# Fused two-block attention (gated attention with folded batch norm, then layer-norm attention) as one hand-synchronised five-engine program

A Trainium2 kernel in raw Bass, reviewed for correctness before it was run.

## The reference

~~~python
import numpy as np
import jax
import jax.numpy as jnp
def _softmax(x, axis=-1):
    return jax.nn.softmax(x, axis=axis)
def _gelu(x):
    return jax.nn.gelu(x, approximate=True)
def _silu(x):
    return jax.nn.silu(x)
def _sigmoid(x):
    return jax.nn.sigmoid(x)
def _layernorm(x, axis=-1, eps=1e-05):
    m = jnp.mean(x, axis=axis, keepdims=True)
    v = jnp.var(x, axis=axis, keepdims=True)
    return (x - m) / jnp.sqrt(v + eps)
def _scatter_add(tgt, idx, src, axis=0):
    return tgt.at[idx].add(src)
def _segment_sum(src, seg, n):
    return jax.ops.segment_sum(src, seg, n)
kernel_name = 'mk_conv_seq_d2_conv_nhwc512_r4_f7cdb4'
def setup_inputs(seed: int=0):
    np.random.seed(seed)
    _w = jnp.asarray
    def _rec_inputs():
        import jax
        import jax.numpy as jnp
        _gk = jax.random.key(seed)
        x = 7.22e-05 + 1 * jax.random.normal(jax.random.fold_in(_gk, 1), (4, 16, 16, 128), jnp.float32)
        return x
    x = _rec_inputs()
    def _L0_conv_setup():
        import jax, jax.numpy as jnp
        import numpy as np
        B, H, W, C = (4, 16, 16, 128)
        EPS = 0.001
        key = jax.random.key(seed)
        ks = jax.random.split(key, 16)
        c8, c2 = (C // 8, C // 2)
        sc = lambda fan_in: 1.0 / np.sqrt(fan_in)
        inp = {'x': jax.random.normal(ks[0], (B, H, W, C), dtype=jnp.float32), 'wf': jax.random.normal(ks[1], (C, c8), dtype=jnp.float32) * sc(C), 'bf': jnp.zeros((c8,), jnp.float32), 'wg': jax.random.normal(ks[2], (C, c8), dtype=jnp.float32) * sc(C), 'bg': jnp.zeros((c8,), jnp.float32), 'wh': jax.random.normal(ks[3], (C, c2), dtype=jnp.float32) * sc(C), 'bh': jnp.zeros((c2,), jnp.float32), 'wo': jax.random.normal(ks[4], (c2, C), dtype=jnp.float32) * sc(c2), 'bo': jnp.zeros((C,), jnp.float32), 'gamma': jax.random.normal(ks[5], (1,), dtype=jnp.float32) * 0.05, 'wc': jax.random.normal(ks[6], (2 * C, C), dtype=jnp.float32) * sc(2 * C), 'bc': jnp.zeros((C,), jnp.float32), 'bn_scale': jnp.ones((C,), jnp.float32), 'bn_bias': jnp.zeros((C,), jnp.float32), 'bn_mean': jnp.zeros((C,), jnp.float32), 'bn_var': jnp.ones((C,), jnp.float32)}
        return inp
    _L0_conv_all = _L0_conv_setup()
    _L0_conv_in = {k: v for k, v in _L0_conv_all.items() if k in ('wf', 'bf', 'wg', 'bg', 'wh', 'bh', 'wo', 'bo', 'gamma', 'wc', 'bc', 'bn_scale', 'bn_bias', 'bn_mean', 'bn_var')}
    del _L0_conv_all
    def _L1_conv_setup():
        import jax, jax.numpy as jnp
        import numpy as np
        B, H, W, C = (4, 16, 16, 128)
        LN_EPS = 0.001
        key = jax.random.key(seed)
        ks = jax.random.split(key, 10)
        s = 1.0 / np.sqrt(C)
        return {'x': jax.random.normal(ks[0], (B, H, W, C), dtype=jnp.float32), 'ln_g': jnp.ones((C,), jnp.float32), 'ln_b': jnp.zeros((C,), jnp.float32), 'Wq': jax.random.normal(ks[1], (C, C), jnp.float32) * s, 'bq': jnp.zeros((C,), jnp.float32), 'Wk': jax.random.normal(ks[2], (C, C), jnp.float32) * s, 'bk': jnp.zeros((C,), jnp.float32), 'Wv': jax.random.normal(ks[3], (C, C), jnp.float32) * s, 'bv': jnp.zeros((C,), jnp.float32), 'Wp': jax.random.normal(ks[4], (C, C), jnp.float32) * s, 'bp': jnp.zeros((C,), jnp.float32)}
    _L1_conv_all = _L1_conv_setup()
    _L1_conv_in = {k: v for k, v in _L1_conv_all.items() if k in ('ln_g', 'ln_b', 'Wq', 'bq', 'Wk', 'bk', 'Wv', 'bv', 'Wp', 'bp')}
    del _L1_conv_all
    return {'x': x, 'L0_conv_wf': _L0_conv_in['wf'], 'L0_conv_bf': _L0_conv_in['bf'], 'L0_conv_wg': _L0_conv_in['wg'], 'L0_conv_bg': _L0_conv_in['bg'], 'L0_conv_wh': _L0_conv_in['wh'], 'L0_conv_bh': _L0_conv_in['bh'], 'L0_conv_wo': _L0_conv_in['wo'], 'L0_conv_bo': _L0_conv_in['bo'], 'L0_conv_gamma': _L0_conv_in['gamma'], 'L0_conv_wc': _L0_conv_in['wc'], 'L0_conv_bc': _L0_conv_in['bc'], 'L0_conv_bn_scale': _L0_conv_in['bn_scale'], 'L0_conv_bn_bias': _L0_conv_in['bn_bias'], 'L0_conv_bn_mean': _L0_conv_in['bn_mean'], 'L0_conv_bn_var': _L0_conv_in['bn_var'], 'L1_conv_ln_g': _L1_conv_in['ln_g'], 'L1_conv_ln_b': _L1_conv_in['ln_b'], 'L1_conv_Wq': _L1_conv_in['Wq'], 'L1_conv_bq': _L1_conv_in['bq'], 'L1_conv_Wk': _L1_conv_in['Wk'], 'L1_conv_bk': _L1_conv_in['bk'], 'L1_conv_Wv': _L1_conv_in['Wv'], 'L1_conv_bv': _L1_conv_in['bv'], 'L1_conv_Wp': _L1_conv_in['Wp'], 'L1_conv_bp': _L1_conv_in['bp']}
def reference(x, L0_conv_wf, L0_conv_bf, L0_conv_wg, L0_conv_bg, L0_conv_wh, L0_conv_bh, L0_conv_wo, L0_conv_bo, L0_conv_gamma, L0_conv_wc, L0_conv_bc, L0_conv_bn_scale, L0_conv_bn_bias, L0_conv_bn_mean, L0_conv_bn_var, L1_conv_ln_g, L1_conv_ln_b, L1_conv_Wq, L1_conv_bq, L1_conv_Wk, L1_conv_bk, L1_conv_Wv, L1_conv_bv, L1_conv_Wp, L1_conv_bp):
    import jax
    import jax.numpy as jnp
    def _L0_conv_ref(x, wf, bf, wg, bg, wh, bh, wo, bo, gamma, wc, bc, bn_scale, bn_bias, bn_mean, bn_var):
        import jax, jax.numpy as jnp
        import numpy as np
        B, H, W, C = (4, 16, 16, 128)
        EPS = 0.001
        b, h, w, c = x.shape
        n = h * w
        xf = x.reshape(b, n, c)
        f = xf @ wf + bf
        g = xf @ wg + bg
        hv = xf @ wh + bh
        s = jnp.einsum('bnd,bmd->bnm', g, f)
        beta = jax.nn.softmax(s, axis=-1)
        o = jnp.einsum('bnm,bmd->bnd', beta, hv)
        o = o @ wo + bo
        att = gamma * o + xf
        cat = jnp.concatenate([att, xf], axis=-1)
        y = cat @ wc + bc
        y = (y - bn_mean) * (bn_scale / jnp.sqrt(bn_var + EPS)) + bn_bias
        y = jax.nn.relu(y)
        return y.reshape(b, h, w, c)
    def _L1_conv_ref(x, ln_g, ln_b, Wq, bq, Wk, bk, Wv, bv, Wp, bp):
        import jax, jax.numpy as jnp
        import numpy as np
        B, H, W, C = (4, 16, 16, 128)
        LN_EPS = 0.001
        b, h_, w_, c = x.shape
        n = h_ * w_
        mu = jnp.mean(x, axis=-1, keepdims=True)
        var = jnp.var(x, axis=-1, keepdims=True)
        hn = (x - mu) * jax.lax.rsqrt(var + LN_EPS) * ln_g + ln_b
        hf = hn.reshape(b, n, c)
        q = hf @ Wq + bq
        k = hf @ Wk + bk
        v = hf @ Wv + bv
        scale = 1.0 / jnp.sqrt(jnp.asarray(c, x.dtype))
        scores = jnp.einsum('bqc,bkc->bqk', q, k) * scale
        attn = jax.nn.softmax(scores, axis=-1)
        o = jnp.einsum('bqk,bkc->bqc', attn, v)
        o = o @ Wp + bp
        return x + o.reshape(b, h_, w_, c)
    def _gn(v, G=32, eps=1e-05):
        B_, H_, W_, C_ = v.shape
        g = v.reshape(B_, H_, W_, G, C_ // G)
        m = jnp.mean(g, axis=(1, 2, 4), keepdims=True)
        s = jnp.var(g, axis=(1, 2, 4), keepdims=True)
        return ((g - m) / jnp.sqrt(s + eps)).reshape(v.shape)
    def _ln_c(v, eps=1e-06):
        m = jnp.mean(v, axis=-1, keepdims=True)
        s = jnp.var(v, axis=-1, keepdims=True)
        return (v - m) / jnp.sqrt(s + eps)
    def _ln_t(v, eps=1e-05):
        m = jnp.mean(v, axis=-1, keepdims=True)
        s = jnp.var(v, axis=-1, keepdims=True)
        return (v - m) / jnp.sqrt(s + eps)
    def _to_tokens(v):
        B_, H_, W_, C_ = v.shape
        return v.reshape(B_, H_ * W_, C_)
    def _from_tokens(t, like):
        return t.reshape(like.shape)
    x = _L0_conv_ref(x, L0_conv_wf, L0_conv_bf, L0_conv_wg, L0_conv_bg, L0_conv_wh, L0_conv_bh, L0_conv_wo, L0_conv_bo, L0_conv_gamma, L0_conv_wc, L0_conv_bc, L0_conv_bn_scale, L0_conv_bn_bias, L0_conv_bn_mean, L0_conv_bn_var)
    x = _L1_conv_ref(x, L1_conv_ln_g, L1_conv_ln_b, L1_conv_Wq, L1_conv_bq, L1_conv_Wk, L1_conv_bk, L1_conv_Wv, L1_conv_bv, L1_conv_Wp, L1_conv_bp)
    return x
_drawn_inputs = setup_inputs
def setup_inputs(seed=0):
    import zlib
    import numpy as np
    out = dict(_drawn_inputs(seed))
    spreads = {'L0_conv_bf': (0.0, 2.0),
     'L0_conv_bg': (0.0, 0.8),
     'L0_conv_bh': (0.0, 0.8),
     'L0_conv_bo': (0.0, 2.0),
     'L0_conv_bc': (0.0, 0.1),
     'L0_conv_bn_scale': (1.0, 0.2),
     'L0_conv_bn_bias': (0.0, 0.1),
     'L0_conv_bn_mean': (0.0, 0.1),
     'L0_conv_bn_var': (1.0, 0.2),
     'L1_conv_ln_g': (1.0, 0.2),
     'L1_conv_ln_b': (0.0, 0.1),
     'L1_conv_bq': (0.0, 0.431),
     'L1_conv_bk': (0.0, 2.0),
     'L1_conv_bv': (0.0, 0.1),
     'L1_conv_bp': (0.0, 0.1)}
    factors = {'L0_conv_wf': 4.028, 'L0_conv_wg': 4.104, 'L0_conv_wh': 3.891, 'L0_conv_wo': 3.969}
    for name, (base, spread) in spreads.items():
        noise = np.random.default_rng([zlib.crc32(name.encode()), seed]).standard_normal(out[name].shape)
        drawn = base * np.exp(spread * noise) if base else spread * noise
        out[name] = jnp.asarray(drawn.astype(out[name].dtype))
    for name, factor in factors.items():
        out[name] = (out[name] * factor).astype(out[name].dtype)
    return out
~~~

## The kernel

A first version; none has passed the check yet.

The kernel runs both attention blocks for all four images in one program, with explicit per-engine step orders and semaphores. Weight products, batch-norm scale and shift, and the output biases are folded on chip, so each attention needs one value projection and one mix. A column of ones in the values yields the softmax denominators. Work of successive images is interleaved, and PSUM evacuation is split between ScalarE and VectorE so that TensorE stays busy.

~~~python
from contextlib import ExitStack
import concourse.bass as bass
from concourse import mybir
F32 = mybir.dt.float32
ALU = mybir.AluOpType
ACT = mybir.ActivationFunctionType
AX_X = mybir.AxisListType.X
P = 128
IMAGES = 4
TOKENS = 256
TILES = TOKENS // P
C = 128
CK = C // 8
CV = C // 2
BLOCK = 32
VW = C + 2
ATTENTIONS = 2 * IMAGES
BN_EPS = 1e-3
LN_EPS = 1e-3
SCORE_SCALE = float(C) ** -0.5
X0, FG_W, COLS = 0, IMAGES * TOKENS, IMAGES * TOKENS + 2 * BLOCK
COL_NAMES = ["bf", "bg", "gamma", "bh", "bo", "ln_g", "ln_b", "bq", "bk", "bv"]
FIRST_W = COLS + len(COL_NAMES)
FOLD0 = ["wc_top", "wc_bottom", "wo_t", "wh_t", "identity"]
FOLD1 = ["wv_t", "wp", "wq", "wk"]
ROWS = ["bn_var", "bn_scale", "bc", "bn_mean", "bn_bias", "bp"]
PE_ORDER = """FG0 FOLD0 X0 S0 S1 X1 FOLD1 T0 X2 S2 M0 T1 X3 S3 M1 T2 H0 M2 T3 Q0 H1 V4 M3 S4 Q1 H2
              V5 T4 S5 Q2 H3 V6 M4 T5 S6 Q3 V7 M5 T6 S7 M6 T7 M7""".split()
ACT_ORDER = """FG0 FOLD0 V0 E0 E1 V1 FOLD1 P0 V2 E2 P1 V3 E3 P2 P3 Q0 V4 E4 Q1
               V5 P4 E5 Q2 V6 P5 E6 Q3 V7 P6 E7 P7""".split()
DVE_ORDER = """FG0 FOLD0 W0 N0 N1 W1 FOLD1 P0 W2 N2 O0 P1 W3 N3 O1 P2 L0 O2 P3 L1 H0 K0 O3 N4 L2 H1 K1
               P4 N5 L3 H2 K2 O4 P5 N6 H3 K3 O5 P6 N7 O6 P7 O7""".split()
def attention_blocks(nc, first, fold0, fold1, rows, out):
    with ExitStack() as ctx:
        def sb(name, shape):
            return ctx.enter_context(nc.sbuf_tensor(name, shape, F32))
        def bank(name):
            return ctx.enter_context(nc.psum_tensor(name, [P, 512], F32))
        def sem(name):
            return ctx.enter_context(nc.semaphore(name))
        first_sb = sb("first_sb", [P, FIRST_W])
        fold0_sb = sb("fold0_sb", [P, len(FOLD0) * C])
        fold1_sb = sb("fold1_sb", [P, len(FOLD1) * C])
        rows_sb = sb("rows_sb", [P, len(ROWS) * C])
        bn_a = sb("bn_a", [P, C])
        minus_half = sb("minus_half", [P, C])
        var_eps = sb("var_eps", [P, C])
        top_a = sb("top_a", [P, C])
        both = sb("both", [P, C])
        wo_top = sb("wo_top", [CV, C])
        w1w2 = sb("w1w2", [P, 2 * C])
        shift = sb("shift", [P, C])
        const0 = sb("const0", [P, TILES, C])
        wvp = sb("wvp", [P, C])
        const1 = sb("const1", [P, TILES, C])
        f_all = sb("f_all", [P, TOKENS])
        g_all = sb("g_all", [P, TOKENS])
        values = sb("values", [P, ATTENTIONS, TILES, VW])
        xw2 = sb("xw2", [P, IMAGES, TILES, C])
        neg_max = sb("neg_max", [P, ATTENTIONS, TILES])
        probs = sb("probs", [P, ATTENTIONS, TILES, TOKENS])
        probs_t = sb("probs_t", [P, ATTENTIONS, TILES, TOKENS])
        inv_sum = sb("inv_sum", [P, ATTENTIONS, TILES])
        pre = sb("pre", [P, IMAGES, TILES, C])
        y = sb("y", [P, IMAGES, TILES, C])
        y_const = sb("y_const", [P, IMAGES, TILES, C])
        stats = sb("stats", [P, IMAGES, TILES, 6])
        mean_var = sb("mean_var", [P, IMAGES, TILES, 2])
        ln_var = sb("ln_var", [P, IMAGES, TILES])
        rstd = sb("rstd", [P, IMAGES, TILES])
        normed = sb("normed", [P, IMAGES, TILES, C])
        h_t = sb("h_t", [P, IMAGES, TOKENS])
        q_t = sb("q_t", [P, IMAGES, TOKENS])
        bq_s = sb("bq_s", [P, 1])
        k_t = sb("k_t", [P, IMAGES, TOKENS])
        result = sb("result", [P, IMAGES, TILES, C])
        score_bank = [bank(f"score_bank{i}") for i in range(2)]
        turn_bank = [bank(f"turn_bank{i}") for i in range(2)]
        mix_bank = [bank(f"mix_bank{i}") for i in range(2)]
        value_bank = bank("value_bank")
        proj_bank = bank("proj_bank")
        def block_of(tile, names, name):
            i = names.index(name)
            return tile[:, i * C:(i + 1) * C]
        x_t = first_sb[:, X0:X0 + IMAGES * TOKENS]
        wf2 = first_sb[:, FG_W:FG_W + BLOCK]
        wg2 = first_sb[:, FG_W + BLOCK:FG_W + 2 * BLOCK]
        col = {n: first_sb[:, COLS + i:COLS + i + 1] for i, n in enumerate(COL_NAMES)}
        row = {n: block_of(rows_sb, ROWS, n) for n in ROWS}
        w = {n: block_of(fold0_sb, FOLD0, n) for n in FOLD0}
        w.update({n: block_of(fold1_sb, FOLD1, n) for n in FOLD1})
        identity = w["identity"]
        first_in, fold0_in, fold1_in, rows_in = (sem(n) for n in ("first_in", "fold0_in", "fold1_in", "rows_in"))
        half_set = sem("half_set")
        ones_set = sem("ones_set")
        fg_made = sem("fg_made")
        f_ready = sem("f_ready")
        g_ready = sem("g_ready")
        bq_scaled = sem("bq_scaled")
        eps_added = sem("eps_added")
        a_powered = sem("a_powered")
        a_ready = sem("a_ready")
        both_added = sem("both_added")
        shift_step = sem("shift_step")
        top_ready = sem("top_ready")
        w2_ready = sem("w2_ready")
        wo_top_made = sem("wo_top_made")
        w1_made = sem("w1_made")
        const0_made = sem("const0_made")
        w1_ready = sem("w1_ready")
        wo_top_ready = sem("wo_top_ready")
        const0_ready = sem("const0_ready")
        wvp_made = sem("wvp_made")
        wvp_ready = sem("wvp_ready")
        const1_made = sem("const1_made")
        const1_ready = sem("const1_ready")
        scores_made = sem("scores_made")
        max_ready = sem("max_ready")
        probs_ready = sem("probs_ready")
        turned = sem("turned")
        turned0_ready = sem("turned0_ready")
        turned1_ready = sem("turned1_ready")
        xv_made = sem("xv_made")
        values_ready = sem("values_ready")
        xw2_ready = sem("xw2_ready")
        mixed = sem("mixed")
        inv_ready = sem("inv_ready")
        mix_read = sem("mix_read")
        relu_ready = sem("relu_ready")
        y_const_ready = sem("y_const_ready")
        stats_ready = sem("stats_ready")
        mean_ready = sem("mean_ready")
        ln_eps_added = sem("ln_eps_added")
        rstd_ready = sem("rstd_ready")
        normed_ready = sem("normed_ready")
        h_turned = sem("h_turned")
        h_ready = sem("h_ready")
        qk_made = sem("qk_made")
        q_ready = sem("q_ready")
        k_ready = sem("k_ready")
        stored = sem("stored")
        block = ctx.enter_context(nc.Block())
        @block.sync
        def _(sp):
            sp.dma_start(first_sb[:], first).then_inc(first_in, 16)
            sp.dma_start(fold1_sb[:], fold1).then_inc(fold1_in, 16)
            for b in range(IMAGES):
                sp.wait_ge(mix_read, TILES * (IMAGES + b + 1))
                sp.dma_start(out[b].rearrange("(t p) c -> p t c", p=P), result[:, b]).then_inc(stored, 16)
            sp.wait_ge(stored, 16 * IMAGES)
        def scores_of(j, t):
            return score_bank[j % 2][:, t * TOKENS:(t + 1) * TOKENS]
        def turn_of(j, t):
            return turn_bank[j % 2][:, t * TOKENS:(t + 1) * TOKENS]
        @block.gpsimd
        def _(pool):
            pool.memset(minus_half[:], -0.5).then_inc(half_set, 1)
            pool.memset(values[:, :, :, C:VW], 1.0).then_inc(ones_set, 1)
            pool.wait_ge(half_set, 1)
            pool.wait_ge(eps_added, 1)
            pool.tensor_tensor(out=bn_a[:], in0=var_eps[:], in1=minus_half[:], op=ALU.pow).then_inc(a_powered, 1)
            for b in range(IMAGES):
                pool.wait_ge(ln_eps_added, b + 1)
                pool.tensor_tensor(out=rstd[:, b], in0=ln_var[:, b], in1=minus_half[:, 0:TILES],
                                   op=ALU.pow).then_inc(rstd_ready, 1)
                if b == 0:
                    pool.wait_ge(const1_ready, TILES)
                pool.wait_ge(relu_ready, b + 1)
                pool.tensor_tensor(out=y_const[:, b], in0=y[:, b], in1=const1[:], op=ALU.add).then_inc(y_const_ready, 1)
        @block.scalar
        def _(act):
            act.dma_start(rows_sb[:], rows.to_broadcast([P, len(ROWS) * C])).then_inc(rows_in, 16)
            act.dma_start(fold0_sb[:], fold0).then_inc(fold0_in, 16)
            def take_g(_):
                act.wait_ge(first_in, 16)
                act.wait_ge(fg_made, 2)
                act.activation(g_all[:], proj_bank[:, TOKENS:2 * TOKENS], ACT.Identity,
                               bias=col["bg"]).then_inc(g_ready, 1)
            def take_folds(n):
                if n == 0:
                    act.wait_ge(wo_top_made, 1)
                    act.activation(wo_top[:], mix_bank[0][0:CV, 0:C], ACT.Copy).then_inc(wo_top_ready, 1)
                    act.wait_ge(w1_made, 1)
                    act.activation(w1w2[:, 0:C], mix_bank[0][:, C:2 * C], ACT.Copy).then_inc(w1_ready, 1)
                else:
                    act.wait_ge(wvp_made, 1)
                    act.activation(wvp[:], mix_bank[1][:, 0:C], ACT.Copy).then_inc(wvp_ready, 1)
            def exponentials(j):
                act.wait_ge(scores_made, TILES * (j + 1))
                act.wait_ge(max_ready, j + 1)
                for t in range(TILES):
                    act.activation(probs[:, j, t], scores_of(j, t), ACT.Exp,
                                   bias=neg_max[:, j, t:t + 1]).then_inc(probs_ready, 1)
            def take_values(j):
                act.wait_ge(xv_made, j + 1)
                act.wait_ge(ones_set, 1)
                span = 2 * C if j < IMAGES else C
                made = value_bank[:, 0:TILES * span].rearrange("p (t n) -> p t n", t=TILES)
                act.activation(values[:, j, :, 0:C], made[:, :, 0:C], ACT.Copy).then_inc(values_ready, 1)
            def take_turned(j):
                act.wait_ge(turned, TILES * (j + 1))
                act.activation(probs_t[:, j, 1], turn_of(j, 1), ACT.Copy).then_inc(turned1_ready, 1)
            def take_q(b):
                act.wait_ge(qk_made, 2 * b + 1)
                act.wait_ge(bq_scaled, 1)
                act.activation(q_t[:, b], proj_bank[:, 0:TOKENS], ACT.Identity, bias=bq_s[:],
                               scale=SCORE_SCALE).then_inc(q_ready, 1)
            steps = {"FG": take_g, "FOLD": take_folds, "E": exponentials, "V": take_values,
                     "P": take_turned, "Q": take_q}
            for step in ACT_ORDER:
                steps[step[:-1]](int(step[-1]))
        @block.vector
        def _(dve):
            def take_f(_):
                dve.wait_ge(first_in, 16)
                dve.wait_ge(fg_made, 1)
                dve.tensor_scalar(f_all[:], proj_bank[:, 0:TOKENS], col["bf"], None, ALU.add).then_inc(f_ready, 1)
                dve.tensor_scalar(bq_s[:], col["bq"], SCORE_SCALE, None, ALU.mult).then_inc(bq_scaled, 1)
            def folds(n):
                if n == 0:
                    dve.wait_ge(rows_in, 16)
                    dve.tensor_scalar(var_eps[:], row["bn_var"], BN_EPS, None, ALU.add).then_inc(eps_added, 1)
                    dve.wait_ge(fold0_in, 16)
                    dve.tensor_tensor(out=both[:], in0=w["wc_top"], in1=w["wc_bottom"], op=ALU.add).then_inc(both_added, 1)
                    dve.tensor_tensor(out=shift[:], in0=row["bc"], in1=row["bn_mean"],
                                      op=ALU.subtract).then_inc(shift_step, 1)
                    dve.wait_ge(a_powered, 1)
                    dve.tensor_tensor(out=bn_a[:], in0=bn_a[:], in1=row["bn_scale"], op=ALU.mult).then_inc(a_ready, 1)
                    dve.wait_ge(a_ready, 1)
                    dve.scalar_tensor_tensor(out=top_a[:], in0=w["wc_top"], scalar=col["gamma"], in1=bn_a[:],
                                             op0=ALU.mult, op1=ALU.mult).then_inc(top_ready, 1)
                    dve.wait_ge(both_added, 1)
                    dve.tensor_tensor(out=w1w2[:, C:2 * C], in0=both[:], in1=bn_a[:], op=ALU.mult).then_inc(w2_ready, 1)
                    dve.wait_ge(shift_step, 1)
                    dve.tensor_tensor(out=shift[:], in0=shift[:], in1=bn_a[:], op=ALU.mult).then_inc(shift_step, 1)
                    dve.wait_ge(shift_step, 2)
                    dve.tensor_tensor(out=shift[:], in0=shift[:], in1=row["bn_bias"], op=ALU.add).then_inc(shift_step, 1)
                    dve.wait_ge(shift_step, 3)
                    dve.wait_ge(const0_made, 1)
                    for t in range(TILES):
                        dve.tensor_tensor(out=const0[:, t], in0=mix_bank[0][:, 2 * C:3 * C], in1=shift[:],
                                          op=ALU.add).then_inc(const0_ready, 1)
                else:
                    dve.wait_ge(const1_made, 1)
                    for t in range(TILES):
                        dve.tensor_tensor(out=const1[:, t], in0=mix_bank[1][:, C:2 * C], in1=row["bp"],
                                          op=ALU.add).then_inc(const1_ready, 1)
            def take_xw2(b):
                dve.wait_ge(xv_made, b + 1)
                dve.wait_ge(const0_ready, TILES)
                made = value_bank[:].rearrange("p (t n) -> p t n", t=TILES)
                dve.tensor_tensor(out=xw2[:, b], in0=made[:, :, C:2 * C], in1=const0[:],
                                  op=ALU.add).then_inc(xw2_ready, 1)
            def maxima(j):
                dve.wait_ge(scores_made, TILES * (j + 1))
                dve.tensor_reduce(neg_max[:, j], score_bank[j % 2][:].rearrange("p (t m) -> p t m", t=TILES),
                                  AX_X, ALU.max, negate=True).then_inc(max_ready, 1)
            def take_turned(j):
                dve.wait_ge(turned, TILES * j + 1)
                dve.tensor_copy(probs_t[:, j, 0], turn_of(j, 0)).then_inc(turned0_ready, 1)
            def take_mixed(j):
                b, last = j % IMAGES, j >= IMAGES
                dve.wait_ge(mixed, j + 1)
                made = mix_bank[j % 2][:, 0:TILES * VW].rearrange("p (t n) -> p t n", t=TILES)
                dve.reciprocal(inv_sum[:, j], made[:, :, C]).then_inc(inv_ready, 1)
                dve.wait_ge(inv_ready, j + 1)
                if last:
                    dve.wait_ge(y_const_ready, b + 1)
                else:
                    dve.wait_ge(xw2_ready, b + 1)
                for t in range(TILES):
                    dve.scalar_tensor_tensor(out=(result if last else pre)[:, b, t], in0=made[:, t, 0:C],
                                             scalar=inv_sum[:, j, t:t + 1],
                                             in1=(y_const if last else xw2)[:, b, t],
                                             op0=ALU.mult, op1=ALU.add).then_inc(mix_read, 1)
                if last:
                    return
                dve.wait_ge(mix_read, TILES * (j + 1))
                dve.tensor_scalar(y[:, b], pre[:, b], 0.0, None, ALU.max).then_inc(relu_ready, 1)
                dve.wait_ge(relu_ready, b + 1)
                for t in range(TILES):
                    dve.bn_stats(stats[:, b, t], y[:, b, t]).then_inc(stats_ready, 1)
                for t in range(TILES):
                    dve.wait_ge(stats_ready, TILES * b + t + 1)
                    dve.bn_aggr(mean_var[:, b, t], stats[:, b, t]).then_inc(mean_ready, 1)
                dve.wait_ge(mean_ready, TILES * (b + 1))
                dve.tensor_scalar(ln_var[:, b], mean_var[:, b, :, 1], LN_EPS, None, ALU.add).then_inc(ln_eps_added, 1)
            def normalise(b):
                dve.wait_ge(rstd_ready, b + 1)
                for t in range(TILES):
                    dve.tensor_scalar(normed[:, b, t], y[:, b, t], mean_var[:, b, t, 0:1], rstd[:, b, t:t + 1],
                                      ALU.subtract, ALU.mult).then_inc(normed_ready, 1)
            def take_h(b):
                dve.wait_ge(h_turned, b + 1)
                dve.tensor_scalar(h_t[:, b], proj_bank[:, 0:TOKENS], col["ln_g"], col["ln_b"],
                                  ALU.mult, ALU.add).then_inc(h_ready, 1)
            def take_k(b):
                dve.wait_ge(qk_made, 2 * b + 2)
                dve.tensor_scalar(k_t[:, b], proj_bank[:, TOKENS:2 * TOKENS], col["bk"], None, ALU.add).then_inc(k_ready, 1)
            steps = {"FG": take_f, "FOLD": folds, "W": take_xw2, "N": maxima, "P": take_turned,
                     "O": take_mixed, "L": normalise, "H": take_h, "K": take_k}
            for step in DVE_ORDER:
                steps[step[:-1]](int(step[-1]))
        @block.tensor
        def _(pe):
            def make_fg(_):
                pe.wait_ge(first_in, 16)
                for n, weights in enumerate((wf2, wg2)):
                    for b in range(IMAGES):
                        mm = pe.matmul(proj_bank[BLOCK * b:BLOCK * (b + 1), n * TOKENS:(n + 1) * TOKENS], weights,
                                       x_t[:, b * TOKENS:(b + 1) * TOKENS], start=True, stop=True)
                    mm.then_inc(fg_made, 1)
            def fold(n):
                if n == 0:
                    pe.wait_ge(fold0_in, 16)
                    pe.wait_ge(top_ready, 1)
                    pe.matmul(mix_bank[0][0:CV, 0:C], w["wo_t"][:, 0:CV], top_a[:], start=True, stop=True).then_inc(wo_top_made, 1)
                    pe.wait_ge(wo_top_ready, 1)
                    pe.matmul(mix_bank[0][:, C:2 * C], w["wh_t"][0:CV, :], wo_top[:], start=True, stop=True).then_inc(w1_made, 1)
                    pe.matmul(mix_bank[0][:, 2 * C:3 * C], col["bh"][0:CV].to_broadcast([CV, P]), wo_top[:],
                              start=True, stop=False)
                    pe.matmul(mix_bank[0][:, 2 * C:3 * C], col["bo"].to_broadcast([P, P]), top_a[:],
                              start=False, stop=True).then_inc(const0_made, 1)
                else:
                    pe.wait_ge(fold1_in, 16)
                    pe.matmul(mix_bank[1][:, 0:C], w["wv_t"], w["wp"], start=True, stop=True).then_inc(wvp_made, 1)
                    pe.matmul(mix_bank[1][:, C:2 * C], col["bv"].to_broadcast([P, P]), w["wp"],
                              start=True, stop=True).then_inc(const1_made, 1)
            def make_scores(j):
                if j >= 2:
                    pe.wait_ge(probs_ready, TILES * (j - 1))
                if j < IMAGES:
                    if j == 0:
                        pe.wait_ge(f_ready, 1)
                        pe.wait_ge(g_ready, 1)
                    at = BLOCK * j
                    queries, keys = g_all[at:at + CK, :], f_all[at:at + CK, :]
                else:
                    b = j - IMAGES
                    pe.wait_ge(q_ready, b + 1)
                    pe.wait_ge(k_ready, b + 1)
                    queries, keys = q_t[:, b], k_t[:, b]
                for t in range(TILES):
                    pe.matmul(scores_of(j, t), queries[:, t * P:(t + 1) * P], keys, start=True,
                              stop=True).then_inc(scores_made, 1)
            def make_xv(j):
                if j == 0:
                    pe.wait_ge(w1_ready, 1)
                    pe.wait_ge(w2_ready, 1)
                else:
                    pe.wait_ge(values_ready, j)
                    pe.wait_ge(xw2_ready, min(j, IMAGES))
                if j < IMAGES:
                    tokens, weights, span = x_t[:, j * TOKENS:(j + 1) * TOKENS], w1w2[:], 2 * C
                else:
                    if j == IMAGES:
                        pe.wait_ge(wvp_ready, 1)
                    pe.wait_ge(h_ready, j - IMAGES + 1)
                    tokens, weights, span = h_t[:, j - IMAGES], wvp[:], C
                for t in range(TILES):
                    mm = pe.matmul(value_bank[:, t * span:(t + 1) * span], tokens[:, t * P:(t + 1) * P], weights,
                                   start=True, stop=True)
                mm.then_inc(xv_made, 1)
            def turn(j):
                if j >= 2:
                    pe.wait_ge(turned0_ready, j - 1)
                    pe.wait_ge(turned1_ready, j - 1)
                for t in range(TILES):
                    pe.wait_ge(probs_ready, TILES * j + t + 1)
                    for m in range(TILES):
                        mm = pe.transpose(turn_of(j, t)[:, m * P:(m + 1) * P], probs[:, j, t, m * P:(m + 1) * P], identity)
                    mm.then_inc(turned, 1)
            def mix(j):
                if j >= 2:
                    pe.wait_ge(mix_read, TILES * (j - 1))
                elif j == 0:
                    pe.wait_ge(w1_ready, 1)
                    pe.wait_ge(const0_ready, TILES)
                else:
                    pe.wait_ge(wvp_ready, 1)
                    pe.wait_ge(const1_ready, TILES)
                pe.wait_ge(values_ready, j + 1)
                for t in range(TILES):
                    pe.wait_ge((turned0_ready, turned1_ready)[t], j + 1)
                    for m in range(TILES):
                        mm = pe.matmul(mix_bank[j % 2][:, t * VW:t * VW + C + 1], probs_t[:, j, t, m * P:(m + 1) * P],
                                       values[:, j, m, 0:C + 1], start=(m == 0), stop=(m == TILES - 1))
                mm.then_inc(mixed, 1)
            def turn_h(b):
                if b == 0:
                    pe.wait_ge(f_ready, 1)
                    pe.wait_ge(g_ready, 1)
                else:
                    pe.wait_ge(q_ready, b)
                    pe.wait_ge(k_ready, b)
                for t in range(TILES):
                    pe.wait_ge(normed_ready, TILES * b + t + 1)
                    mm = pe.transpose(proj_bank[:, t * P:(t + 1) * P], normed[:, b, t], identity)
                mm.then_inc(h_turned, 1)
            def make_qk(b):
                if b == 0:
                    pe.wait_ge(fold1_in, 16)
                pe.wait_ge(h_ready, b + 1)
                for n, name in enumerate(("wq", "wk")):
                    pe.matmul(proj_bank[:, n * TOKENS:(n + 1) * TOKENS], w[name], h_t[:, b], start=True,
                              stop=True).then_inc(qk_made, 1)
            steps = {"FG": make_fg, "FOLD": fold, "S": make_scores, "X": make_xv, "V": make_xv, "T": turn,
                     "M": mix, "H": turn_h, "Q": make_qk}
            for step in PE_ORDER:
                steps[step[:-1]](int(step[-1]))
OUT_SHAPE = (IMAGES, 16, 16, C)
def kernel(**inputs):
    import numpy as np
    import concourse.bacc as bacc
    from concourse.bass_utils import run_bass_kernel_spmd
    given = {n.removeprefix("L0_conv_").removeprefix("L1_conv_"): np.asarray(a) for n, a in inputs.items()}
    def padded(a, columns):
        out = np.zeros((P, columns), np.float32)
        out[:a.shape[0], :a.shape[1]] = a
        return out
    def column(name):
        a = given[name].reshape(-1)
        if name in ("bf", "bg"):
            a = np.tile(a, P // CK)
        if name == "gamma":
            a = np.tile(a, P)
        return padded(a[:, None], 1)
    wc = given["wc"]
    blocks = {
        "wc_top": wc[:C], "wc_bottom": wc[C:], "wo_t": given["wo"].T, "wh_t": given["wh"].T, "identity": np.eye(C),
        "wv_t": given["Wv"].T, "wp": given["Wp"], "wq": given["Wq"], "wk": given["Wk"],
    }
    arrays = {
        "first": np.concatenate([given["x"].reshape(IMAGES * TOKENS, C).T]
                                + [given[n] for n in ("wf", "wf", "wg", "wg")]
                                + [column(n) for n in COL_NAMES], axis=1),
        "fold0": np.concatenate([padded(blocks[n], C) for n in FOLD0], axis=1),
        "fold1": np.concatenate([padded(blocks[n], C) for n in FOLD1], axis=1),
        "rows": np.concatenate([given[n] for n in ROWS])[None, :],
    }
    arrays = {n: np.ascontiguousarray(a) for n, a in arrays.items()}
    nc = bacc.Bacc("TRN2", target_bir_lowering=False, num_devices=1)
    args = [nc.dram_tensor(n, a.shape, F32, kind="ExternalInput").ap() for n, a in arrays.items()]
    out = nc.dram_tensor("out", (IMAGES, TOKENS, C), F32, kind="ExternalOutput").ap()
    attention_blocks(nc, *args, out)
    got = run_bass_kernel_spmd(nc, [arrays], core_ids=[0])
    return got.results[0]["out"].reshape(OUT_SHAPE)
~~~

## The check

The check is the build for the chip, then a run in the instruction-level simulator with its race detector on. The run must end, and the outputs must be finite and agree with the reference within bounds. The ways it can end:

A. it passes
B. a data race: two accesses to the same memory (SBUF, PSUM or DRAM) that nothing orders, a PSUM bank conflict among them
C. a semaphore race: a wait that different increments can meet, or an increment or clear that is not ordered with a wait and can change what the wait sees
D. deadlock or hang: instructions wait on each other for ever, whether the build finds the cycle, the simulator stops, or the run times out
E. NaN or inf turns up in an output or on the way
F. wrong values: finite, but they differ from the reference by more than the check allows
G. a read of memory that was never written or still holds another tile's data, or an access out of bounds
H. the build refuses the kernel: no space, an operand or instruction that the hardware rules do not allow, or a check of the builder such as low-precision accumulation
I. the chip stops the program with an error

## The review, before the run

**Algebra.** `wo_top = wo @ (gamma*wc_top*a)` and `w1 = wh @ wo_top` are right. So are the `to_broadcast` bias matmuls and `wvp = Wv @ Wp`. Softmax rows sum to one, so the constants may be added after mixing. `bq_s` carries the score scale. Queries are `g` and keys are `f`, as in the reference.

**Layouts.** `wf2` is 32 wide, so each image fills one quadrant. The tiled `bf` matches through p % 16. The `first` width is 1024 + 64 + 10 = 1098. Eight [128, 512] fp32 tensors fill PSUM exactly, and SBUF use is far below the limit.

**Numerics.** Exp takes `-max` as its bias. Both `pow` inputs are positive. The denominators are at least about 1.

**Uninitialised reads.** The ones columns are ordered by `act.wait_ge(ones_set, 1)` ahead of `values_ready`. Every DMA semaphore is waited on before its data is used.

**Same-engine reads.** VectorE waits on `a_ready`, `both_added`, `shift_step`, `inv_ready`, `mix_read`, `relu_ready`, `stats_ready` and `mean_ready`. Pool waits on `half_set`.

**Semaphores.** Each compute semaphore has one producing engine. `stored` is waited on only at its total, 64. The store for image b waits for `mix_read` of 10, 12, 14 and 16, which O4 to O7 supply.

**Deadlock.** Walking the three step lists together closes.
- X1 needs V0 and W0, and T2 needs both P0 steps.
- H0 needs L0, which follows O0 and the Pool `rstd`. H1 needs Q0 on ScalarE and K0.
- M4 needs `mix_read` of 6, supplied by O2.
- No cycle was found.

**PSUM reuse by bytes.** All of these are ordered:
- `make_scores` waits for `probs_ready`.
- `turn` waits for both `turned0_ready` and `turned1_ready`.
- `make_xv` waits for `values_ready` and `xw2_ready`.
- `mix` waits for `mix_read`.
- `turn_h` waits for the previous `q_ready` and `k_ready`.

**PSUM reuse by bank is not ordered.** The Trainium skill's page "PSUM — Partial Sum Buffer" says two engines on one bank and quadrant collide even at disjoint columns, two reads included. The guard must therefore cover the bank, not the address.

The first case comes in the first step. `make_fg` writes f to `proj_bank[:, 0:256]` and raises `fg_made` to 1. It then writes g to columns 256:512 of the same 2 KiB bank with no wait. VectorE passes `dve.wait_ge(fg_made, 1)` and reads `proj_bank[:, 0:TOKENS]`. Four g matmuls across all four quadrants remain unordered with that read. In `proj_bank`, `g_ready` and `f_ready` protect only PE's later writes, from H0 on. ScalarE's g read, after `fg_made` of 2, is also unordered with VectorE's f read.

The same pattern recurs:
- In FOLD0, ScalarE reads w1 after `w1_made` while PE writes the const0 columns of `mix_bank[0]`. FOLD1 does the same in `mix_bank[1]`.
- In `take_turned`, VectorE starts at `TILES * j + 1` while PE still transposes t = 1 into the same `turn_bank`. ScalarE then reads the other half.
- `take_values` and `take_xw2` both read `value_bank` after the same `xv_made`.
- `take_q` reads after `2 * b + 1` while PE writes the wk half of `proj_bank`.

A detector that works by bank stops at the `proj_bank` read in `take_f`. One that compares only bytes finds nothing here, because the columns are always disjoint.

**Build.** Smaller doubts are `ALU.pow` in a Pool `tensor_tensor`, zero-step stationary operands, and matmul operands starting at partition 96. The "TensorE: Matmul & The Clock Gate" page allows tile positions up to 96.

**Least trusted place:** `dve.wait_ge(fg_made, 1)` in `take_f`, against the n = 1 matmuls of `make_fg`.

Chances: A 29%, B 53%, C 2%, D 3%, E 2%, F 3%, G 1%, H 6%, I 1%.

Forecast: B

## The result

The version failed with a data race.

~~~text
PsumBankConflict: PSUM bank conflict (core 0): DVE READ(proj_bank) and the earlier PE WRITE(proj_bank) both use PSUM bank 7, partitions 0-31, and nothing orders them: the earlier instruction is PE instruction #5 and engine DVE is only synchronized with PE instructions through #4. Two engines may not access one 2048-byte PSUM bank within the same 32-partition quadrant at the same time, reads included and whether or not their bytes overlap (here partitions 0-31 on PE and 0-127 on DVE): the bank is one single-ported RAM per partition and the hardware does not arbitrate. On trn2 the NEFF runs to completion and NRT reports TRAINIUM_NC_ERROR_TYPE_PSUM_COLLISION (NRT_EXEC_COMPLETED_WITH_ERR, code 1004), a colliding read can return corrupted data and a colliding Activation or DVE write is mostly dropped; measured for every pairing of a PE write, an Activation read or write and a DVE read or write in one block, clean across quadrants and across banks. Order the two with a semaphore wait, or put them on different banks. (neuron-cc's scheduler fences such pairs, in a pass concourse does not run; Tile serializes the accesses to each PSUM bank.)
Prior Instruction I-383 :  PE Matmult out=[dt.float32@proj_bank_set+256:[[512, 32], [1, 256]]] in=[dt.float32@first_sb_set:[[1098, 128], [1, 256]], dt.float32@first_sb_set+1056:[[1098, 128], [1, 32]]] start_tensor_calc=True stop_tensor_calc=True tile_size=(128, 32) tile_position=(0, 0) 
Current Instruction I-188 : DVE TensorScalarPtr wait:S[fg_made]>=1 out=[dt.float32@f_all_set:[[256, 128], [1, 256]]] in=[dt.float32@proj_bank_set:[[512, 128], [1, 256]], dt.float32@first_sb_set+1088:[[1098, 128], [1, 1]]] op0=AluOpType.add reverse0=False op1=AluOpType.bypass reverse1=False apply_transpose=False is_tensor_scalar_addr=False is_scalar_tensor_tensor=False is_tensor_tensor_scan=False negate_second_output=False  update:S[f_ready]++1
~~~

## The repair

A later version passed the same check. Against the failing version:

~~~diff
--- before.py
+++ after.py
@@ -28,7 +28,7 @@
               V5 T4 S5 Q2 H3 V6 M4 T5 S6 Q3 V7 M5 T6 S7 M6 T7 M7""".split()
 ACT_ORDER = """FG0 FOLD0 V0 E0 E1 V1 FOLD1 P0 V2 E2 P1 V3 E3 P2 P3 Q0 V4 E4 Q1
                V5 P4 E5 Q2 V6 P5 E6 Q3 V7 P6 E7 P7""".split()
-DVE_ORDER = """FG0 FOLD0 W0 N0 N1 W1 FOLD1 P0 W2 N2 O0 P1 W3 N3 O1 P2 L0 O2 P3 L1 H0 K0 O3 N4 L2 H1 K1
+DVE_ORDER = """FG0 FOLD0 N0 N1 FOLD1 P0 N2 O0 P1 N3 O1 P2 L0 O2 P3 L1 H0 K0 O3 N4 L2 H1 K1
                P4 N5 L3 H2 K2 O4 P5 N6 H3 K3 O5 P6 N7 O6 P7 O7""".split()
 def attention_blocks(nc, first, fold0, fold1, rows, out):
     with ExitStack() as ctx:
@@ -55,7 +55,7 @@
         const1 = sb("const1", [P, TILES, C])
         f_all = sb("f_all", [P, TOKENS])
         g_all = sb("g_all", [P, TOKENS])
-        values = sb("values", [P, ATTENTIONS, TILES, VW])
+        values = sb("values", [P, ATTENTIONS, TILES, 2, VW])
         xw2 = sb("xw2", [P, IMAGES, TILES, C])
         neg_max = sb("neg_max", [P, ATTENTIONS, TILES])
         probs = sb("probs", [P, ATTENTIONS, TILES, TOKENS])
@@ -75,10 +75,11 @@
         k_t = sb("k_t", [P, IMAGES, TOKENS])
         result = sb("result", [P, IMAGES, TILES, C])
         score_bank = [bank(f"score_bank{i}") for i in range(2)]
-        turn_bank = [bank(f"turn_bank{i}") for i in range(2)]
-        mix_bank = [bank(f"mix_bank{i}") for i in range(2)]
+        turn_bank = [bank(f"turn_bank{t}") for t in range(TILES)]
+        mix_bank = bank("mix_bank")
         value_bank = bank("value_bank")
-        proj_bank = bank("proj_bank")
+        q_bank = bank("q_bank")
+        k_bank = bank("k_bank")
         def block_of(tile, names, name):
             i = names.index(name)
             return tile[:, i * C:(i + 1) * C]
@@ -150,15 +151,18 @@
             sp.wait_ge(stored, 16 * IMAGES)
         def scores_of(j, t):
             return score_bank[j % 2][:, t * TOKENS:(t + 1) * TOKENS]
-        def turn_of(j, t):
-            return turn_bank[j % 2][:, t * TOKENS:(t + 1) * TOKENS]
         @block.gpsimd
         def _(pool):
             pool.memset(minus_half[:], -0.5).then_inc(half_set, 1)
-            pool.memset(values[:, :, :, C:VW], 1.0).then_inc(ones_set, 1)
+            pool.memset(values[:, :, :, 0, C:VW], 1.0).then_inc(ones_set, 1)
             pool.wait_ge(half_set, 1)
             pool.wait_ge(eps_added, 1)
             pool.tensor_tensor(out=bn_a[:], in0=var_eps[:], in1=minus_half[:], op=ALU.pow).then_inc(a_powered, 1)
+            for b in range(IMAGES):
+                if b == 0:
+                    pool.wait_ge(const0_ready, TILES)
+                pool.wait_ge(values_ready, b + 1)
+                pool.tensor_tensor(out=xw2[:, b], in0=values[:, b, :, 1, 0:C], in1=const0[:], op=ALU.add).then_inc(xw2_ready, 1)
             for b in range(IMAGES):
                 pool.wait_ge(ln_eps_added, b + 1)
                 pool.tensor_tensor(out=rstd[:, b], in0=ln_var[:, b], in1=minus_half[:, 0:TILES],
@@ -174,17 +178,17 @@
             def take_g(_):
                 act.wait_ge(first_in, 16)
                 act.wait_ge(fg_made, 2)
-                act.activation(g_all[:], proj_bank[:, TOKENS:2 * TOKENS], ACT.Identity,
+                act.activation(g_all[:], k_bank[:, 0:TOKENS], ACT.Identity,
                                bias=col["bg"]).then_inc(g_ready, 1)
             def take_folds(n):
                 if n == 0:
                     act.wait_ge(wo_top_made, 1)
-                    act.activation(wo_top[:], mix_bank[0][0:CV, 0:C], ACT.Copy).then_inc(wo_top_ready, 1)
+                    act.activation(wo_top[:], mix_bank[0:CV, 0:C], ACT.Copy).then_inc(wo_top_ready, 1)
                     act.wait_ge(w1_made, 1)
-                    act.activation(w1w2[:, 0:C], mix_bank[0][:, C:2 * C], ACT.Copy).then_inc(w1_ready, 1)
+                    act.activation(w1w2[:, 0:C], value_bank[:, 0:C], ACT.Copy).then_inc(w1_ready, 1)
                 else:
                     act.wait_ge(wvp_made, 1)
-                    act.activation(wvp[:], mix_bank[1][:, 0:C], ACT.Copy).then_inc(wvp_ready, 1)
+                    act.activation(wvp[:], turn_bank[1][:, 0:C], ACT.Copy).then_inc(wvp_ready, 1)
             def exponentials(j):
                 act.wait_ge(scores_made, TILES * (j + 1))
                 act.wait_ge(max_ready, j + 1)
@@ -194,16 +198,16 @@
             def take_values(j):
                 act.wait_ge(xv_made, j + 1)
                 act.wait_ge(ones_set, 1)
-                span = 2 * C if j < IMAGES else C
-                made = value_bank[:, 0:TILES * span].rearrange("p (t n) -> p t n", t=TILES)
-                act.activation(values[:, j, :, 0:C], made[:, :, 0:C], ACT.Copy).then_inc(values_ready, 1)
+                kinds = 2 if j < IMAGES else 1
+                made = value_bank[:, 0:TILES * kinds * C].rearrange("p (t k n) -> p t k n", t=TILES, k=kinds)
+                act.activation(values[:, j, :, 0:kinds, 0:C], made, ACT.Copy).then_inc(values_ready, 1)
             def take_turned(j):
                 act.wait_ge(turned, TILES * (j + 1))
-                act.activation(probs_t[:, j, 1], turn_of(j, 1), ACT.Copy).then_inc(turned1_ready, 1)
+                act.activation(probs_t[:, j, 1], turn_bank[1][:, 0:TOKENS], ACT.Copy).then_inc(turned1_ready, 1)
             def take_q(b):
                 act.wait_ge(qk_made, 2 * b + 1)
                 act.wait_ge(bq_scaled, 1)
-                act.activation(q_t[:, b], proj_bank[:, 0:TOKENS], ACT.Identity, bias=bq_s[:],
+                act.activation(q_t[:, b], q_bank[:, 0:TOKENS], ACT.Identity, bias=bq_s[:],
                                scale=SCORE_SCALE).then_inc(q_ready, 1)
             steps = {"FG": take_g, "FOLD": take_folds, "E": exponentials, "V": take_values,
                      "P": take_turned, "Q": take_q}
@@ -214,7 +218,7 @@
             def take_f(_):
                 dve.wait_ge(first_in, 16)
                 dve.wait_ge(fg_made, 1)
-                dve.tensor_scalar(f_all[:], proj_bank[:, 0:TOKENS], col["bf"], None, ALU.add).then_inc(f_ready, 1)
+                dve.tensor_scalar(f_all[:], q_bank[:, 0:TOKENS], col["bf"], None, ALU.add).then_inc(f_ready, 1)
                 dve.tensor_scalar(bq_s[:], col["bq"], SCORE_SCALE, None, ALU.mult).then_inc(bq_scaled, 1)
             def folds(n):
                 if n == 0:
@@ -238,30 +242,24 @@
                     dve.wait_ge(shift_step, 3)
                     dve.wait_ge(const0_made, 1)
                     for t in range(TILES):
-                        dve.tensor_tensor(out=const0[:, t], in0=mix_bank[0][:, 2 * C:3 * C], in1=shift[:],
+                        dve.tensor_tensor(out=const0[:, t], in0=turn_bank[0][:, 0:C], in1=shift[:],
                                           op=ALU.add).then_inc(const0_ready, 1)
                 else:
                     dve.wait_ge(const1_made, 1)
                     for t in range(TILES):
-                        dve.tensor_tensor(out=const1[:, t], in0=mix_bank[1][:, C:2 * C], in1=row["bp"],
+                        dve.tensor_tensor(out=const1[:, t], in0=mix_bank[:, 0:C], in1=row["bp"],
                                           op=ALU.add).then_inc(const1_ready, 1)
-            def take_xw2(b):
-                dve.wait_ge(xv_made, b + 1)
-                dve.wait_ge(const0_ready, TILES)
-                made = value_bank[:].rearrange("p (t n) -> p t n", t=TILES)
-                dve.tensor_tensor(out=xw2[:, b], in0=made[:, :, C:2 * C], in1=const0[:],
-                                  op=ALU.add).then_inc(xw2_ready, 1)
             def maxima(j):
                 dve.wait_ge(scores_made, TILES * (j + 1))
                 dve.tensor_reduce(neg_max[:, j], score_bank[j % 2][:].rearrange("p (t m) -> p t m", t=TILES),
                                   AX_X, ALU.max, negate=True).then_inc(max_ready, 1)
             def take_turned(j):
                 dve.wait_ge(turned, TILES * j + 1)
-                dve.tensor_copy(probs_t[:, j, 0], turn_of(j, 0)).then_inc(turned0_ready, 1)
+                dve.tensor_copy(probs_t[:, j, 0], turn_bank[0][:, 0:TOKENS]).then_inc(turned0_ready, 1)
             def take_mixed(j):
                 b, last = j % IMAGES, j >= IMAGES
                 dve.wait_ge(mixed, j + 1)
-                made = mix_bank[j % 2][:, 0:TILES * VW].rearrange("p (t n) -> p t n", t=TILES)
+                made = mix_bank[:, 0:TILES * VW].rearrange("p (t n) -> p t n", t=TILES)
                 dve.reciprocal(inv_sum[:, j], made[:, :, C]).then_inc(inv_ready, 1)
                 dve.wait_ge(inv_ready, j + 1)
                 if last:
@@ -292,12 +290,12 @@
                                       ALU.subtract, ALU.mult).then_inc(normed_ready, 1)
             def take_h(b):
                 dve.wait_ge(h_turned, b + 1)
-                dve.tensor_scalar(h_t[:, b], proj_bank[:, 0:TOKENS], col["ln_g"], col["ln_b"],
+                dve.tensor_scalar(h_t[:, b], q_bank[:, 0:TOKENS], col["ln_g"], col["ln_b"],
                                   ALU.mult, ALU.add).then_inc(h_ready, 1)
             def take_k(b):
                 dve.wait_ge(qk_made, 2 * b + 2)
-                dve.tensor_scalar(k_t[:, b], proj_bank[:, TOKENS:2 * TOKENS], col["bk"], None, ALU.add).then_inc(k_ready, 1)
-            steps = {"FG": take_f, "FOLD": folds, "W": take_xw2, "N": maxima, "P": take_turned,
+                dve.tensor_scalar(k_t[:, b], k_bank[:, 0:TOKENS], col["bk"], None, ALU.add).then_inc(k_ready, 1)
+            steps = {"FG": take_f, "FOLD": folds, "N": maxima, "P": take_turned,
                      "O": take_mixed, "L": normalise, "H": take_h, "K": take_k}
             for step in DVE_ORDER:
                 steps[step[:-1]](int(step[-1]))
@@ -307,24 +305,25 @@
                 pe.wait_ge(first_in, 16)
                 for n, weights in enumerate((wf2, wg2)):
                     for b in range(IMAGES):
-                        mm = pe.matmul(proj_bank[BLOCK * b:BLOCK * (b + 1), n * TOKENS:(n + 1) * TOKENS], weights,
+                        mm = pe.matmul((q_bank, k_bank)[n][BLOCK * b:BLOCK * (b + 1), 0:TOKENS], weights,
                                        x_t[:, b * TOKENS:(b + 1) * TOKENS], start=True, stop=True)
                     mm.then_inc(fg_made, 1)
             def fold(n):
                 if n == 0:
                     pe.wait_ge(fold0_in, 16)
                     pe.wait_ge(top_ready, 1)
-                    pe.matmul(mix_bank[0][0:CV, 0:C], w["wo_t"][:, 0:CV], top_a[:], start=True, stop=True).then_inc(wo_top_made, 1)
+                    pe.matmul(mix_bank[0:CV, 0:C], w["wo_t"][:, 0:CV], top_a[:], start=True, stop=True).then_inc(wo_top_made, 1)
                     pe.wait_ge(wo_top_ready, 1)
-                    pe.matmul(mix_bank[0][:, C:2 * C], w["wh_t"][0:CV, :], wo_top[:], start=True, stop=True).then_inc(w1_made, 1)
-                    pe.matmul(mix_bank[0][:, 2 * C:3 * C], col["bh"][0:CV].to_broadcast([CV, P]), wo_top[:],
+                    pe.matmul(value_bank[:, 0:C], w["wh_t"][0:CV, :], wo_top[:], start=True, stop=True).then_inc(w1_made, 1)
+                    pe.matmul(turn_bank[0][:, 0:C], col["bh"][0:CV].to_broadcast([CV, P]), wo_top[:],
                               start=True, stop=False)
-                    pe.matmul(mix_bank[0][:, 2 * C:3 * C], col["bo"].to_broadcast([P, P]), top_a[:],
+                    pe.matmul(turn_bank[0][:, 0:C], col["bo"].to_broadcast([P, P]), top_a[:],
                               start=False, stop=True).then_inc(const0_made, 1)
                 else:
                     pe.wait_ge(fold1_in, 16)
-                    pe.matmul(mix_bank[1][:, 0:C], w["wv_t"], w["wp"], start=True, stop=True).then_inc(wvp_made, 1)
-                    pe.matmul(mix_bank[1][:, C:2 * C], col["bv"].to_broadcast([P, P]), w["wp"],
+                    pe.matmul(turn_bank[1][:, 0:C], w["wv_t"], w["wp"], start=True, stop=True).then_inc(wvp_made, 1)
+                    pe.wait_ge(wo_top_ready, 1)
+                    pe.matmul(mix_bank[:, 0:C], col["bv"].to_broadcast([P, P]), w["wp"],
                               start=True, stop=True).then_inc(const1_made, 1)
             def make_scores(j):
                 if j >= 2:
@@ -349,7 +348,6 @@
                     pe.wait_ge(w2_ready, 1)
                 else:
                     pe.wait_ge(values_ready, j)
-                    pe.wait_ge(xw2_ready, min(j, IMAGES))
                 if j < IMAGES:
                     tokens, weights, span = x_t[:, j * TOKENS:(j + 1) * TOKENS], w1w2[:], 2 * C
                 else:
@@ -362,47 +360,49 @@
                                    start=True, stop=True)
                 mm.then_inc(xv_made, 1)
             def turn(j):
-                if j >= 2:
-                    pe.wait_ge(turned0_ready, j - 1)
-                    pe.wait_ge(turned1_ready, j - 1)
-                for t in range(TILES):
+                for t in range(TILES):
+                    if j >= 1:
+                        pe.wait_ge((turned0_ready, turned1_ready)[t], j)
+                    elif t == 0:
+                        pe.wait_ge(const0_ready, TILES)
+                    else:
+                        pe.wait_ge(wvp_ready, 1)
                     pe.wait_ge(probs_ready, TILES * j + t + 1)
                     for m in range(TILES):
-                        mm = pe.transpose(turn_of(j, t)[:, m * P:(m + 1) * P], probs[:, j, t, m * P:(m + 1) * P], identity)
+                        mm = pe.transpose(turn_bank[t][:, m * P:(m + 1) * P], probs[:, j, t, m * P:(m + 1) * P], identity)
                     mm.then_inc(turned, 1)
             def mix(j):
-                if j >= 2:
-                    pe.wait_ge(mix_read, TILES * (j - 1))
-                elif j == 0:
-                    pe.wait_ge(w1_ready, 1)
-                    pe.wait_ge(const0_ready, TILES)
-                else:
-                    pe.wait_ge(wvp_ready, 1)
+                if j == 0:
+                    pe.wait_ge(ones_set, 1)
                     pe.wait_ge(const1_ready, TILES)
+                else:
+                    pe.wait_ge(mix_read, TILES * j)
                 pe.wait_ge(values_ready, j + 1)
                 for t in range(TILES):
                     pe.wait_ge((turned0_ready, turned1_ready)[t], j + 1)
                     for m in range(TILES):
-                        mm = pe.matmul(mix_bank[j % 2][:, t * VW:t * VW + C + 1], probs_t[:, j, t, m * P:(m + 1) * P],
-                                       values[:, j, m, 0:C + 1], start=(m == 0), stop=(m == TILES - 1))
+                        mm = pe.matmul(mix_bank[:, t * VW:t * VW + C + 1], probs_t[:, j, t, m * P:(m + 1) * P],
+                                       values[:, j, m, 0, 0:C + 1], start=(m == 0), stop=(m == TILES - 1))
                 mm.then_inc(mixed, 1)
             def turn_h(b):
                 if b == 0:
                     pe.wait_ge(f_ready, 1)
-                    pe.wait_ge(g_ready, 1)
                 else:
                     pe.wait_ge(q_ready, b)
-                    pe.wait_ge(k_ready, b)
                 for t in range(TILES):
                     pe.wait_ge(normed_ready, TILES * b + t + 1)
-                    mm = pe.transpose(proj_bank[:, t * P:(t + 1) * P], normed[:, b, t], identity)
+                    mm = pe.transpose(q_bank[:, t * P:(t + 1) * P], normed[:, b, t], identity)
                 mm.then_inc(h_turned, 1)
             def make_qk(b):
                 if b == 0:
                     pe.wait_ge(fold1_in, 16)
                 pe.wait_ge(h_ready, b + 1)
-                for n, name in enumerate(("wq", "wk")):
-                    pe.matmul(proj_bank[:, n * TOKENS:(n + 1) * TOKENS], w[name], h_t[:, b], start=True,
+                if b == 0:
+                    pe.wait_ge(g_ready, 1)
+                else:
+                    pe.wait_ge(k_ready, b)
+                for out_bank, name in ((q_bank, "wq"), (k_bank, "wk")):
+                    pe.matmul(out_bank[:, 0:TOKENS], w[name], h_t[:, b], start=True,
                               stop=True).then_inc(qk_made, 1)
             steps = {"FG": make_fg, "FOLD": fold, "S": make_scores, "X": make_xv, "V": make_xv, "T": turn,
                      "M": mix, "H": turn_h, "Q": make_qk}
~~~

## Why

**The fault.** `make_fg` writes two products into one PSUM bank. `n = 0` (f) goes to columns 0:256 of `proj_bank`, and `n = 1` (g) goes to columns 256:512. After the four f matmuls, `mm.then_inc(fg_made, 1)` raises `fg_made` to 1, and PE goes on to g with no wait. On VectorE, `dve.wait_ge(fg_made, 1)` is then satisfied, and `take_f` reads `proj_bank[:, 0:TOKENS]` on all 128 partitions.

The message fits this count. VectorE is synchronised with PE "through #4", the four f matmuls, and the earlier access is #5. Its output offset is +256, its weights start at 1056 = 1024 + 32, which is `wg2`, and its moving operand is at column 0. So it is `n = 1`, `b = 0`, on partitions 0-31. The reader's scalar at 1088 = `COLS` is `bf`. The columns are disjoint, but bank and quadrant are the same, and nothing orders the pair.

**What removes it.** `proj_bank` becomes `q_bank` and `k_bank`. The f product goes to `q_bank` and g to `k_bank`, so once `fg_made` is 1, PE no longer writes the bank VectorE reads. ScalarE reads g from `k_bank`, which also separates its read from VectorE's. The next writers stay guarded: `turn_h(0)` waits for `f_ready` before writing `q_bank`, and `make_qk(0)` waits for `g_ready` before writing `k_bank`. This is a cure, because the two engines now use different banks.

**Other pairs of the same kind.** The tool stopped at the first conflict, so none of these was reported. By the code they had no order either, and the repair separates each:
- `take_q` could read q while PE wrote k. The split into two banks covers it.
- `take_turned` on VectorE could read half 0 while PE transposed half 1 or ScalarE read it. `turn_bank` is now indexed by `t`, with a wait per bank on the previous step's reader.
- ScalarE and VectorE both read `value_bank` after one `xv_made`. Now only ScalarE reads it, copying both parts into the wider `values`. GpSimd, which cannot touch PSUM, adds `const0` from SBUF. `take_xw2`, its `W` steps and the `xw2_ready` wait on PE go away.
- The fold products shared `mix_bank[0]` and `mix_bank[1]`. They now use `value_bank`, `turn_bank[0]`, `turn_bank[1]` and `mix_bank`, and `turn` and `mix` wait for `const0_ready`, `wvp_ready` and `const1_ready`.

**Lines that only make room or follow.** PSUM has eight banks, so the second projection bank is paid for by merging the two `mix_bank` tensors into one. That is why `mix` now waits for `mix_read` of `TILES * j`. The memset and `mix` operand with an extra index follow the new shape of `values`. The added `pe.wait_ge(ones_set, 1)` repeats an order that ScalarE's wait and `values_ready` already give. The second `pe.wait_ge(wo_top_ready, 1)` repeats a wait PE passed in FOLD0. Neither bears on the reported conflict.

**Not settled.** No version with only the `proj_bank` split was run, so the evidence does not show which other pair would have been reported next. Waiting for `fg_made` of 2 in `take_f` and ordering ScalarE's g read against that read should clear this one site (not run). It would leave the others.

## On a chip

Yes, it can do harm on a chip. The Trainium skill's page "PSUM — Partial Sum Buffer" says the hardware does not arbitrate such accesses: the run completes with status 1004 and colliding reads mostly return wrong data, which here would put corrupted f values into the scores. No chip run of this kernel is shown, so whether the two accesses overlap in time there is unproven.

## The review in hindsight

The forecast was right, and the site was exact. The deciding step was to check PSUM reuse twice, once by bytes and once by bank. The byte check passed everywhere; the bank check put `dve.wait_ge(fg_made, 1)` against the `n = 1` matmuls of `make_fg`, the pair the tool printed.

The real flaw is the hedge "One that compares only bytes finds nothing here", with 29% left on a pass. The check's own wording for B counts "a PSUM bank conflict among them", so a detector that compares only bytes was not a serious possibility.

The list of further sites was also incomplete. In FOLD0 it named ScalarE's w1 read against PE's const0 writes, but not against VectorE's const0 read, which waits for `const0_made` and not for `w1_ready`. For `take_q` it named PE's wk write, but not VectorE's `take_k` read of the same bank.

## What to carry to other kernels

In a hand-synchronised kernel, list the accesses per PSUM bank and quadrant, not per column range, and find the semaphore that orders every pair of different engines, two reads included. Be suspicious wherever a semaphore is raised part-way through filling a bank so that one engine may start on its half, and wherever two engines evacuate halves of one bank after the same increment. Products that different engines handle at the same time belong in different banks. When that needs a ninth bank, free one by merging buffers and tightening the reuse wait, or let one engine evacuate the whole bank after PE's last write to it, and then list the pairs again.
